# A change to a kernel

A Trainium2 kernel in raw Bass for eight cores. Each change is traced through the code before it is run; then its result is given, and at the end why.

## The inputs

From the reference program:

~~~python
kernel_name = 'mk_sandwich_d1_jaxref_r8_49f40a'
~~~

The reference program's inputs, by name, type and shape, before any split over the cores:

~~~text
L0_attn_x: float32 [8, 512, 128]
L0_attn_w_qkv: float32 [128, 6144]
L0_attn_w_out: float32 [1024, 128]
L0_ffn_router_W: float32 [128, 15]
L0_ffn_router_b: float32 [15]
L0_ffn_sW1: float32 [128, 128]
L0_ffn_sb1: float32 [128]
L0_ffn_sW2: float32 [128, 128]
L0_ffn_sb2: float32 [128]
L0_ffn_eW1: float32 [15, 128, 128]
L0_ffn_eb1: float32 [15, 128]
L0_ffn_eW2: float32 [15, 128, 128]
L0_ffn_eb2: float32 [15, 128]
~~~

## The kernel

This version passes the check below. Parts that the changes do not touch are left out, as marked.

~~~python
from contextlib import ExitStack
import concourse.bass as bass
from concourse import mybir
CORES = 8
P = 128
S, D = 512, 128
H = 8
NT = S // P
E = 15
EA = E + 1
EP = 16
TOPK = 3
# ... lines 13 to 18 left out
QKVS = dict(qu=0, ku=1, vu=2, q=3, k=4, v=5)
HALVES = [(0, NT // 2), (NT // 2, NT)]
# ... lines 21 to 29 left out
def runs_of(u):
    heads = [h for h, _ in UNITS[u]]
    return [(h, heads.index(h), heads.index(h) + heads.count(h)) for h in sorted(set(heads))]
# ... lines 33 to 100 left out
HALF_TILES = NT // 2
W1_PARTS = 4
def tile(t, to=None):
    return slice(t * P, (t + 1 if to is None else to) * P)
def castle_moe(nc, x, w_qkv, w_out, router_w, router_b, s_w1, s_b1, s_w2, s_b2, e_w1, e_b1, e_w2, e_b2, out):
    ALU, ACT, AX = mybir.AluOpType, mybir.ActivationFunctionType, mybir.AxisListType
    ctx = ExitStack()
    with ctx:
        def sb(name, shape, dt=F32):
            return ctx.enter_context(nc.sbuf_tensor(name, shape, dt))
        vu = sb("vu", [P, NT, H * D])
        hidden = vu[:, :, :].rearrange("p t n -> p (t n)").rearrange("p (e n) -> p e n", e=EA)
        vp_hi, vp_lo = sb("vp_hi", [P, NT - 1, H * D], F32R), sb("vp_lo", [P, NT - 1, H * D], F32R)
        MID_TILE, LAST_TILE = (hi - 1 for _, hi in HALVES)
# ... lines 115 to 145 left out
        wv_hi, wv_lo = sb("wv_hi", [P, H * D], F32R), sb("wv_lo", [P, H * D], F32R)
        wu_hi, wu_lo = sb("wu_hi", [P, H * D], F32R), sb("wu_lo", [P, H * D], F32R)
# ... lines 148 to 150 left out
        w_raw = dict(vu=work[:, 5 * 1024:6 * 1024], qu=work[:, 6 * 1024:7 * 1024], ku=vp_whole[MID_TILE][:, :],
                     q=vp_whole[LAST_TILE][:, :], k=w2_flat[:, 0:1024], v=w2_flat[:, 1024:2048])
        b1_raw, b1 = sb("b1_raw", [P, D]), sb("b1", [P, EA])
        b2 = sb("b2", [P, D])
        rw = sb("rw", [P, EP])
        rb = sb("rb", [P, E])
        ident, quarter = sb("ident", [P, P]), sb("quarter", [P, NT, P])
        x_in = sb("x_in", [P, NT, D])
        xn = sb("xn", [P, NT, D])
        x1n = xn
        xn_t, xn_hi, xn_lo = sb("xn_t", [P, S]), sb("xn_hi", [P, S], F32R), sb("xn_lo", [P, S], F32R)
        q_hi, q_lo, qu_t = sb("q_hi", [P, S], F32R), sb("q_lo", [P, S], F32R), sb("qu_t", [P, S])
        qu_hi, qu_lo = sb("qu_hi", [P, S], F32R), sb("qu_lo", [P, S], F32R)
        q_first = sb("q_first", [P, 2, P])
        neg_max, row_sum, row_inv = sb("neg_max", [P, NT]), sb("row_sum", [P, NT]), sb("row_inv", [P, NT])
        stats, mv = sb("stats", [P, NT, 6]), sb("mv", [P, NT, 2])
        var_eps, rstd, half_power = sb("var_eps", [P, NT]), sb("rstd", [P, NT]), sb("half_power", [P, NT])
        y_t, y_hi, y_lo = xn_t, qu_hi, qu_lo
        top, route_sum, route_inv = sb("top", [P, NT]), sb("route_sum", [P, NT]), sb("route_inv", [P, NT])
        N_MAX = 8
        logits, gates = sb("logits", [P, NT, E]), sb("gates", [P, NT, E + N_MAX - TOPK])
        top8, chosen, others = sb("top8", [P, NT, N_MAX]), sb("chosen", [P, NT, N_MAX]), sb("others", [P, NT, E + N_MAX - TOPK])
        cw, cw_t = qu_t[:, :].rearrange("p (t e) -> p t e", t=NT), sb("cw_t", [P, S])
        bank = [ctx.enter_context(nc.psum_tensor(f"bank{n}", [P, 512], F32)) for n in range(8)]
# ... lines 175 to 181 stand in the diff
        HID_BANK = [b_la, *b_rows]
        YE_BANK = [*b_pt, b_att]
        LAST_BANK = [b_u, b_q]
        b_tokens = [b_pt[1], b_q]
# ... lines 186 to 201 stand in the diff
            logits_made logits_shifted gates_exped route_step cw_ready
            cwt_made cwt_moved bias_made bias_moved hid_made hid_ready ye_made ye_added ye_weighed shared_added shared_joined ffn_normed ffn_centred result_ready tile_ready last_ye""".split()
        s = {n: ctx.enter_context(nc.semaphore(n)) for n in names + ["w_vu_right"] + ["w_" + n for n in QKVS]}
        def p_blocks(dst, src, u, slots):
            if len(slots) == 2 and len(runs_of(u)) == 2:
                at = p_place(u, slots[-1], 0) * P
                yield dst[:, at:at + 2 * P], src[:, 0:2 * P]
                return
            at = 0
            for c in sorted(slots):
                tiles, place = UNITS[u][c][1] + 1, p_place(u, c, 0)
                n = min(tiles, NT - 1)
                step = p_place(u, c, 1) - place
                first = min(place, P_TILES - step * n)
                blocks = dst[:, first * P:(first + step * n) * P].rearrange("p (j q) -> p j q", j=n)
                yield (blocks[:, :, (place - first) * P:(place - first + 1) * P],
                       src[:, at:at + n * P].rearrange("p (j q) -> p j q", j=n))
                at += tiles * P
        def by_head(queries, heads):
            return queries[:, :].rearrange("p (h n) -> p h n", h=heads)
        def of_heads(queries, c):
            return by_head(queries, 2)[:, :, tile(c)]
        def split_queries(u):
            heads = len(runs_of(u))
            return heads, S // heads - (P if first_slots(u) else 0)
        def row_place(u, n):
            c = rows_of(u)[n]
            w = (UNITS[u][c][1] + 1) * P
            at = n % 2 * S // 2 if short_rows(u) else 0
            return b_rows[n // 2 if short_rows(u) else n % 2][:, at:at + w]
        def p_bank(u, g):
            return (b_pt[0], b_pt[1], b_q, b_pt[0] if u == LAST else b_u)[g]
        block = ctx.enter_context(nc.Block())
        xv = x.rearrange("(t p) d -> p t d", p=P)
        ov = out.rearrange("(t p) d -> p t d", p=P)
        order = ["qu", "ku", "q", "k", "v"]
        products = [("mu", 0, 1), ("mq", 2, 3), ("wv", 4, None)]
# ... lines 239 to 245 stand in the diff
            at = QKVS["vu"] * 1024
            sp.dma_start(w_raw["vu"][:, columns(0)], w_qkv[:, at:at + 512]).then_inc(s["w_vu"], 16)
            sp.dma_start(w_raw["vu"][:, columns(1)], w_qkv[:, at + 512:at + 1024]).then_inc(s["w_vu_right"], 16)
            for n in order:
                sp.dma_start(w_raw[n], w_qkv[:, QKVS[n] * 1024:(QKVS[n] + 1) * 1024]).then_inc(s["w_" + n], 16)
            sp.dma_start(wo_raw[:, :, :], w_out.rearrange("(h p) n -> p h n", p=P)).then_inc(s["wo_loaded"], 16)
            sp.dma_start(w1_raw[:, 0:E, :], e_w1.rearrange("e d n -> d e n")).then_inc(s["ffn_loaded"], 16)
            sp.dma_start(w1_raw[:, E, :], s_w1).then_inc(s["ffn_loaded"], 16)
            sp.wait_ge(s["wt_made"], 2 * len(order))
            sp.dma_start(w2[:, 0:E, :], e_w2.rearrange("e d n -> d e n")).then_inc(s["ffn_loaded"], 16)
            sp.dma_start(w2[:, E, :], s_w2).then_inc(s["ffn_loaded"], 16)
            sp.wait_ge(s["pads_made"], 2)
            sp.dma_start(b1_raw[0:E, :], e_b1).then_inc(s["ffn_loaded"], 16)
            sp.dma_start(b1_raw[E:EA, :], s_b1.rearrange("(a n) -> a n", a=1)).then_inc(s["ffn_loaded"], 16)
            sp.dma_start(b2[0:E, :], e_b2).then_inc(s["ffn_loaded"], 16)
            sp.dma_start(b2[E:EA, :], s_b2.rearrange("(a n) -> a n", a=1)).then_inc(s["ffn_loaded"], 16)
            sp.dma_start(rw[:, 0:E], router_w).then_inc(s["ffn_loaded"], 16)
            sp.dma_start(rb[:, :], router_b.partition_broadcast(P)).then_inc(s["rb_loaded"], 16)
            lo, hi = HALVES[0]
            sp.wait_ge(s["result_ready"], 1)
            sp.dma_start(ov[:, lo:hi, :], result[:, lo:hi, :]).then_inc(s["stored"], 16)
            t = HALVES[1][0]
            sp.wait_ge(s["tile_ready"], 1)
            sp.dma_start(ov[:, t, :], result[:, t, :]).then_inc(s["stored"], 16)
            sp.wait_ge(s["stored"], 16 * 3)
        @block.gpsimd
        def _(pool):
# ... lines 273 to 310 left out
            def join_values(half):
                c = slice(half * 512, half * 512 + 512)
                pool.wait_ge(s["val_moved_v"], VALUES_V.index(8 + 2 * MID_TILE + half) + 1)
                g.tensor_tensor(vp_whole[MID_TILE][:, c], vp_hi[:, MID_TILE, c].bitcast(F32), vp_lo[:, MID_TILE, c].bitcast(F32), ALU.add)\
                    .then_inc(s["mid_made"], 1)
            def join_turned(n):
                t = tile(*HALVES[n])
                pool.wait_ge(s["ylo_made"], n + 1)
                g.tensor_tensor(y_t[:, t], y_hi[:, t].bitcast(F32), y_lo[:, t].bitcast(F32), ALU.add).then_inc(s["y_joined"], 1)
            def split_w1(part):
                pool.wait_ge(s["w1_hi_made"], part + 1)
                e = slice(part * EA // W1_PARTS, (part + 1) * EA // W1_PARTS)
                g.tensor_tensor(w1_lo[:, e, :], w1_raw[:, e, :], w1_hi[:, e, :].bitcast(F32), ALU.subtract)\
                    .then_inc(s["w1_lo_made"], 1)
            def add_shared(n, e):
                lo, hi = HALVES[n]
                k = SHARED_ORDER.index((n, e))
                pool.wait_ge(s["bias_moved"], n + 1)
                pool.wait_ge(s["ye_weighed"], HALF_TILES * (k + 1))
                if k:
                    pool.wait_ge(s["shared_added"], k)
                w = weighed[:, HALF_TILES * (k % 2):HALF_TILES * (k % 2 + 1), :]
                g.tensor_tensor(shared[:, lo:hi, :], shared[:, lo:hi, :], w, ALU.add).then_inc(s["shared_added"], 1)
            def make_result(n):
                lo, hi = HALVES[n]
                pool.wait_ge(s["rstd_made"], norms[0])
                for t in range(lo, hi):
                    last = g.tensor_scalar(normed[:, t, :], ffn[:, t, :], mv[:, t, 0:1], rstd[:, t:t + 1], ALU.subtract, ALU.mult)
# ... lines 339 to 354 stand in the diff
            for u in range(NU):
                unit(u)
                if u < 2:
                    join_values(u)
                elif u < 2 + W1_PARTS:
                    split_w1(u - 2)
                if u == 2:
                    pad_gates()
                if u == LAST:
                    join_turned(0)
            for stage, n, e in FFN_STEPS:
                if stage in ("att_stats", "x1_stats", "finish"):
                    inverse_root(*HALVES[n])
                elif stage == "x1_turned":
                    join_turned(n)
                elif stage == "result":
                    make_result(n)
                elif stage == "expert" and e in SHARED[n]:
                    add_shared(n, e)
        @block.tensor
        def _(pe):
            mm = nc.tensor.matmul
            def mm3(dst, a_hi, a_lo, c_hi, c_lo, start=True, stop=True, skip=False):
                mm(dst, a_lo, c_hi, start=start, stop=False, skip_group_check=skip)
                mm(dst, a_hi, c_lo, start=False, stop=False, skip_group_check=skip)
                return mm(dst, a_hi, c_hi, start=False, stop=stop, skip_group_check=skip)
            def value_group(k):
# ... lines 382 to 403 stand in the diff
                else:
                    pe.wait_ge(s["val_moved_a"], VALUES_A.index(k) + 1)
            def project(dst, hi_part, lo_part, u, made):
                for h, a, b in runs_of(u):
                    c, t = slice(h * D, (h + 1) * D), tile(UNITS[u][a][1], UNITS[u][b - 1][1] + 1)
                    last = mm3(dst[:, tile(a, b)], hi_part[:, c], lo_part[:, c], xn_hi[:, t], xn_lo[:, t])
                last.then_inc(s[made], 1)
            def project_u(u):
                project(b_u, mu_hi, mu_lo, u, "u_made")
            def project_q(u):
                project(b_q, mq_hi, mq_lo, u, "q_made")
            def lookahead_logits(u):
                pe.wait_ge(s["u_moved"], u + 1)
                if u:
                    pe.wait_ge(s["silu_made"], u)
                if len(runs_of(u)) == 1:
                    for c, (_, t) in enumerate(UNITS[u]):
                        last = mm(b_la[:, tile(c)], xn_t[:, tile(t)], qu_t[:, tile(c)], start=True, stop=True)
                else:
                    for c in range(HALF_TILES):
                        t = tile(UNITS[u][c][1])
                        last = mm3(of_heads(b_la, c), xn_hi[:, t], xn_lo[:, t], of_heads(qu_hi, c), of_heads(qu_lo, c))
                last.then_inc(s["quku_made"], 1)
            def lookahead_sum(u):
                pe.wait_ge(s["la_made"], u + 1)
                for c, (h, t) in enumerate(UNITS[u]):
                    last = mm(b_la[:, tile(c)], la_t[:, c, :], vu[:, t, h * D:(h + 1) * D], start=True, stop=True)
                last.then_inc(s["su_made"], 1)
            def score_row(u, n):
# ... lines 433 to 436 left out
                if c in first_slots(u):
                    last = mm(row_place(u, n), q_first[:, first_slots(u).index(c), :], xn_t[:, 0:w], start=True, stop=True)
                else:
                    last = mm3(row_place(u, n), q_hi[:, tile(c)], q_lo[:, tile(c)], xn_hi[:, 0:w], xn_lo[:, 0:w])
                last.then_inc(s["row_made"], 1)
            def transpose_rows(u, g):
                slots = groups_of(u)[g]
                pe.wait_ge(s["row_normed"], NT * u + rows_of(u).index(slots[-1]) + 1)
# ... lines 445 to 448 left out
                elif g == 3:
# ... lines 450 to 456 left out
            def attend(u, products):
                early, late = attends_of(u) if products else ([], [])
                for (h, a, b), j in products:
                    t = max(j, UNITS[u][a][1])
                    c0 = a + t - UNITS[u][a][1]
                    c, at = slice(h * D, (h + 1) * D), p_place(u, c0, j) * P
                    done = ((h, a, b), j) == late[-1] and u in HALF_DONE
                    if j == UNITS[u][b - 1][1]:
                        if j == MID_TILE:
                            pe.wait_ge(s["mid_made"], 2)
                        last = mm(b_att[:, tile(j)], vp_whole[j][:, c], p_last[u % 2][:, b // HALF_TILES - 1, :],
                                  start=False, stop=done, skip_group_check=True)
                    else:
                        last = mm3(b_att[:, tile(t, t + b - c0)], vp_hi[:, j, c], vp_lo[:, j, c],
# ... lines 471 to 474 left out
            def unit(u):
# ... lines 476 to 491 left out
                if u + 2 < NU:
                    project_u(u + 2)
# ... lines 494 to 507 left out
                if u == 0:
                    value_group(14)
                    value_group(15)
# ... lines 511 to 539 left out
            def router_logits(n):
                lo, hi = HALVES[n]
                pe.wait_ge(s["y_joined"], n + 1)
                for t in range(lo, hi):
                    last = mm(b_tail[n][:, t * EP:(t + 1) * EP], y_t[:, tile(t)], rw[:, :], start=True, stop=True)
# ... lines 545 to 552 left out
            def gate_bias(n):
                lo, hi = HALVES[n]
                pe.wait_ge(s["cwt_moved"], n + 1)
                pe.wait_ge(s["hid_ready"], HIDDEN_ORDER.index((n, E)) + 1)
                for t in range(lo, hi):
                    mm(b_tail[n][:, tile(t)], cw_t[:, tile(t)], b2[:, :], start=True, stop=False)
                    last = mm(b_tail[n][:, tile(t)], hidden[:, E, tile(t - lo)], w2[:, E, :], start=False, stop=True)
                last.then_inc(s["bias_made"], 1)
            def hidden_layer(n, e):
                lo, hi = HALVES[n]
                k, w = HIDDEN_ORDER.index((n, e)), (hi - lo) * P
                if e == E:
                    pe.wait_ge(s["ylo_made"], n + 1)
                    pe.wait_ge(s["w1_lo_made"], W1_PARTS)
# ... lines 567 to 570 left out
                mm3(HID_BANK[k % len(HID_BANK)][:, 0:w], w1_hi[:, e, :], w1_lo[:, e, :], y_hi[:, tile(lo, hi)], y_lo[:, tile(lo, hi)])\
                    .then_inc(s["hid_made"], 1)
            def output_layer(n, e):
                lo, hi = HALVES[n]
                k = EXPERT_ORDER.index((n, e))
                pe.wait_ge(s["hid_ready"], HIDDEN_ORDER.index((n, e)) + 1)
                if k >= len(YE_BANK):
                    before = EXPERT_ORDER[k - len(YE_BANK)]
                    if before in SHARED_ORDER:
                        pe.wait_ge(s["ye_weighed"], HALF_TILES * (SHARED_ORDER.index(before) + 1))
                    else:
                        pe.wait_ge(s["ye_added"], HALF_TILES * (OWN_ORDER.index(before) + 1))
                if (n, e) == EXPERT_ORDER[-1]:
                    pe.wait_ge(s["bias_moved"], len(HALVES))
                    for t, b in enumerate(LAST_BANK):
                        mm(b[:, tile(t)], hidden[:, e, tile(t)], w2[:, e, :], start=True, stop=True).then_inc(s["last_ye"], 1)
                    return
                for t in range(hi - lo):
                    last = mm(YE_BANK[k % len(YE_BANK)][:, tile(t)], hidden[:, e, tile(t)], w2[:, e, :], start=True, stop=True)
                last.then_inc(s["ye_made"], 1)
            def ffn_step(stage, n, e):
                if stage == "att_tokens":
                    att_tokens(n)
                elif stage == "x1_turned":
                    x1_turned(n)
                elif stage == "logits":
                    router_logits(n)
                elif stage == "gates_turned":
                    gates_turned(n)
                elif stage == "gate_bias":
                    gate_bias(n)
                elif stage == "hidden":
                    hidden_layer(n, e)
                elif stage == "expert":
                    output_layer(n, e)
            def turn_weights(k):
                m, half = k // 2, k % 2
# ... lines 608 to 613 stand in the diff
                last.then_inc(s["wt_made"], 1)
            def multiply_weights(k):
                _, left, right = products[k // 2]
                half = k % 2
                pe.wait_ge(s["wt_moved_v" if half else "wt_moved_a"], (left if right is None else right) + 1)
                if right is None:
                    pe.wait_ge(s["wo_loaded"], 16)
                if k < 2:
                    wait_values(VALUE_BANK.index(PRODUCT_BANK[k]))
                elif k < 4:
                    pe.wait_ge(s["prod_lo"], k - 1)
                for n in range(4):
                    h = half * 4 + n
                    rhs = wo_raw[:, h, :] if right is None else w_t[:, right, h * D:(h + 1) * D]
                    last = mm(bank[PRODUCT_BANK[k]][:, tile(n)], w_t[:, left, h * D:(h + 1) * D], rhs, start=True, stop=True)
                last.then_inc(s["prod_made"], 1)
            pe.wait_ge(s["zeros_made"], 1)
            def warm(n):
                for _ in range(n):
                    mm(b_att[:, 0:P], p_last[0][:, 0, :], p_last[0][:, 0, :], start=True, stop=True)
            warm(WARM_UP)
            pe.wait_ge(s["consts_made"], N_CONSTS)
            for n, (lo, hi) in enumerate(HALVES):
                warm(KEEP_WARM[n])
                pe.wait_ge(s["xn_ready"], n + 1)
                for t in range(lo, hi):
                    last = nc.tensor.transpose(XT_BANK[n][:, tile(t)], xn[:, t, :], ident[:, :])
                last.then_inc(s["xt_made"], 1)
# ... lines 642 to 672 stand in the diff
            lookahead_sum(0)
            project_u(1)
            for k in range(12, 14):
                value_group(k)
            pe.wait_ge(s["ffn_loaded"], 16 * 9)
            nc.tensor.transpose(b_pt[0][:, 0:P], b1_raw[:, :], ident[:, :]).then_inc(s["b1_made"], 1)
            for u in range(NU):
                unit(u)
            early, late = attends_of(NU - 1)
            pe.wait_ge(s["pt_moved"], GROUP0[NU] - 1)
            attend(NU - 1, early)
            for todo in LAST_UNIT_STEPS[-1]:
                ffn_step(*todo)
            pe.wait_ge(s["pt_moved"], GROUP0[NU])
            attend(NU - 1, late)
            for todo in FFN_STEPS:
                ffn_step(*todo)
        @block.scalar
        def _(act):
            a = nc.scalar.activation
            def move_values(k):
                act.wait_ge(s["val_made"], k + 1)
                t, half = value_place(k)
                c = columns(half)
                if k < 8:
                    a(vu[:, t, c], value_bank(k)[:, :], ACT.Copy).then_inc(s["val_moved_a"], 1)
                elif k < 14:
                    a(vp_hi[:, t, c], value_bank(k)[:, :], ACT.Copy).then_inc(s["val_hi"], 1)
                else:
                    a(vp_whole[LAST_TILE][:, c], value_bank(k)[:, :], ACT.Copy).then_inc(s["val_moved_a"], 1)
            def move_u(u):
                act.wait_ge(s["u_made"], u + 1)
                if len(runs_of(u)) == 1:
                    a(qu_t[:, :], b_u[:, :], ACT.Copy).then_inc(s["u_moved"], 1)
                else:
                    a(qu_hi[:, :], b_u[:, :], ACT.Copy).then_inc(s["uhi_made"], 1)
            def q_high(u):
                act.wait_ge(s["q_made"], u + 1)
                heads, split = split_queries(u)
                if split < S // heads:
                    a(q_first[:, 0:heads, :], by_head(b_q, heads)[:, :, 0:P], ACT.Copy)
                a(by_head(q_hi, heads)[:, :, S // heads - split:], by_head(b_q, heads)[:, :, S // heads - split:], ACT.Copy)\
                    .then_inc(s["qhi_made"], 1)
            def tanh_logits(u):
                act.wait_ge(s["quku_made"], u + 1)
                a(b_la[:, :], b_la[:, :], ACT.Tanh, scale=0.5).then_inc(s["tanh_la"], 1)
# ... lines 719 to 727 left out
            def p_high(u, g):
                act.wait_ge(s["pt_made"], GROUP0[u] + g + 1)
                tiles = sum(UNITS[u][c][1] + 1 for c in groups_of(u)[g])
                for c in groups_of(u)[g]:
                    if UNITS[u][c][1] == UNITS[u][-1][1]:
                        a(p_last[u % 2][:, (c + 1) // HALF_TILES - 1, :], p_bank(u, g)[:, tile(tiles - 1)], ACT.Copy)
                for dst, src in p_blocks(p_hi[u % 2], p_bank(u, g), u, groups_of(u)[g]):
                    last = a(dst, src, ACT.Copy)
                last.then_inc(s["pt_hi"], 1)
            def att_moved(n):
                t = tile(*HALVES[n])
                act.wait_ge(s["att_made"], n + 1)
                a(att_t[:, t], b_att[:, t], ACT.Copy).then_inc(s["att_moved"], 1)
            def y_high(n):
                t = tile(*HALVES[n])
                act.wait_ge(s["yt_made"], n + 1)
                a(y_hi[:, t], b_tail[n][:, t], ACT.Copy).then_inc(s["yhi_made"], 1)
            def unit(u):
                for n in range(NT):
                    exp_row(u, n)
                    if n == 0 and u + 1 < NU:
                        tanh_logits(u + 1)
                    if n == 1 and u + 2 < NU:
                        move_u(u + 2)
# ... lines 752 to 756 left out
                if u == 0:
                    move_values(15)
# ... lines 759 to 767 left out
            def w1_high(part):
                e = slice(part * EA // W1_PARTS, (part + 1) * EA // W1_PARTS)
                act.wait_ge(s["ffn_loaded"], 16 * 9)
                a(w1_hi[:, e, :], w1_raw[:, e, :], ACT.Copy).then_inc(s["w1_hi_made"], 1)
# ... lines 772 to 775 left out
            def move_gates(n):
                t = tile(*HALVES[n])
                act.wait_ge(s["cwt_made"], n + 1)
                a(cw_t[:, t], b_tail[n][:, t], ACT.Copy).then_inc(s["cwt_moved"], 1)
            def relu(n, e):
                lo, hi = HALVES[n]
                k, w = HIDDEN_ORDER.index((n, e)), (hi - lo) * P
                act.wait_ge(s["hid_made"], k + 1)
                a(hidden[:, e, 0:w], HID_BANK[k % len(HID_BANK)][:, 0:w], ACT.Relu, bias=b1[:, e:e + 1]).then_inc(s["hid_ready"], 1)
            def weigh_expert(n, e):
                lo, hi = HALVES[n]
                k, ye = SHARED_ORDER.index((n, e)), EXPERT_ORDER.index((n, e))
# ... lines 788 to 791 left out
                for t in range(lo, hi):
                    a(weighed[:, HALF_TILES * (k % 2) + t - lo, :], YE_BANK[ye % len(YE_BANK)][:, tile(t - lo)], ACT.Copy,
                      scale=cw[:, t, e:e + 1]).then_inc(s["ye_weighed"], 1)
            def move_bias(n):
                lo, hi = HALVES[n]
                act.wait_ge(s["bias_made"], n + 1)
                a(shared[:, lo:hi, :], b_tail[n][:, tile(lo, hi)].rearrange("p (t n) -> p t n", n=D), ACT.Copy).then_inc(s["bias_moved"], 1)
            def ffn_step(stage, n, e):
                if stage == "att_moved":
                    att_moved(n)
                elif stage == "x1_turned":
                    y_high(n)
                elif stage == "exp_gates":
                    exp_gates(n)
                elif stage == "gates_turned":
                    move_gates(n)
                elif stage == "hidden":
                    relu(n, e)
                elif stage == "gate_bias":
                    move_bias(n)
                elif stage == "expert" and e in SHARED[n]:
                    weigh_expert(n, e)
            def move_weights(k):
                act.wait_ge(s["wt_made"], k + 1)
                a(w_t[:, k // 2, 0:512], bank[4 + k % 4][:, :], ACT.Copy).then_inc(s["wt_moved_a"], 1)
            def product_high(k):
                act.wait_ge(s["prod_made"], k + 1)
                hi = prod_dst[products[k // 2][0]][0]
                a(hi[:, (k % 2) * 512:(k % 2) * 512 + 512], bank[PRODUCT_BANK[k]][:, :], ACT.Copy,
                  scale=1.0 if k >= 4 else SCALE).then_inc(s["prod_hi"], 1)
            def value_weights_high(half):
                act.wait_ge(s["w_vu_right" if half else "w_vu"], 16)
                a(wu_hi[:, columns(half)], w_raw["vu"][:, columns(half)], ACT.Copy).then_inc(s["wu_hi_made"], 1)
            def turned_high(n):
# ... lines 826 to 854 stand in the diff
            move_u(1)
            for k in range(12, 14):
                move_values(k)
            act.wait_ge(s["b1_made"], 1)
            a(b1[:, :], b_pt[0][:, 0:EA], ACT.Copy).then_inc(s["b1_moved"], 1)
            act.wait_ge(s["consts_made"], N_CONSTS)
            for u in range(NU):
                unit(u)
            for todo in LAST_UNIT_STEPS[-1] + FFN_STEPS:
                ffn_step(*todo)
            t = HALVES[1][1] - 1
            act.wait_ge(s["tile_ready"], HALF_TILES)
            act.dma_start(ov[:, t, :], result[:, t, :]).then_inc(s["stored"], 16)
        @block.vector
        def _(dve):
            v = nc.vector
            norms, summed, steps = [0], [0], [0]
            def row_sums(tiles, lo, hi, wait_tile=None):
                norms[0] += 1
                for t in range(lo, hi):
                    if wait_tile:
                        wait_tile(t)
                    v.bn_stats(stats[:, t, :], tiles(t)).then_inc(s["stats_made"], 1)
                    summed[0] += 1
            def row_variances(lo, hi):
# ... lines 880 to 884 left out
                v.tensor_scalar(var_eps[:, lo:hi], mv[:, lo:hi, 1], EPS, None, ALU.add).then_inc(s["var_made"], 1)
# ... lines 886 to 888 left out
            def normalise(dst, tiles, lo, hi, rooted=None):
                dve.wait_ge(s["rstd_made"], rooted or norms[0])
                for t in range(lo, hi):
                    last = v.tensor_scalar(dst[:, t, :], tiles(t), mv[:, t, 0:1], rstd[:, t:t + 1], ALU.subtract, ALU.mult)
# ... lines 893 to 895 left out
            def att_tile(t):
                return b_tokens[t // HALF_TILES][:, tile(t)]
# ... lines 898 to 901 left out
            def low_part(dst, src, hi):
                return v.tensor_tensor(dst, src, hi.bitcast(F32), ALU.subtract)
            def move_values(k):
                dve.wait_ge(s["val_made"], k + 1)
                t, half = value_place(k)
                c = columns(half)
                v.tensor_copy(vu[:, t, c] if k < 8 else vp_whole[LAST_TILE][:, c], value_bank(k)[:, :]).then_inc(s["val_moved_v"], 1)
            def value_low(k):
                dve.wait_ge(s["val_hi"], k - 7)
                t, half = value_place(k)
                c = columns(half)
                low_part(vp_lo[:, t, c], value_bank(k)[:, :], vp_hi[:, t, c]).then_inc(s["val_moved_v"], 1)
            def p_low(u, g):
                dve.wait_ge(s["pt_hi"], GROUP0[u] + g + 1)
                slots = groups_of(u)[g]
                for (dst, src), (hi, _) in zip(p_blocks(p_lo[u % 2], p_bank(u, g), u, slots), p_blocks(p_hi[u % 2], p_bank(u, g), u, slots)):
                    last = low_part(dst, src, hi)
                last.then_inc(s["pt_moved"], 1)
            def q_low(u):
                dve.wait_ge(s["qhi_made"], u + 1)
                heads, split = split_queries(u)
                low_part(*(by_head(q, heads)[:, :, S // heads - split:] for q in (q_lo, b_q, q_hi))).then_inc(s["qlo_made"], 1)
            def u_low(u):
                if len(runs_of(u)) == 2:
                    dve.wait_ge(s["uhi_made"], sum(len(runs_of(w)) == 2 for w in range(u + 1)))
                    low_part(qu_lo[:, :], b_u[:, :], qu_hi[:, :]).then_inc(s["u_moved"], 1)
            def lookahead(u):
                dve.wait_ge(s["tanh_la"], u + 1)
                v.scalar_tensor_tensor(la_t[:, :, :], b_la[:, :].rearrange("p (t q) -> p t q", q=P), 1.0,
                                       quarter[:, :, :], ALU.add, ALU.mult).then_inc(s["la_made"], 1)
            def silu(u):
                dve.wait_ge(s["tanh_made"], u + 1)
                v.scalar_tensor_tensor(diag[u % 2], tanh_su[:, :, :], 1.0, b_la[:, :].rearrange("p (t q) -> p t q", q=P),
                                       ALU.subtract, ALU.mult).then_inc(s["silu_made"], 1)
            def max_row(u, n):
# ... lines 937 to 939 left out
                v.tensor_tensor_reduce(out=probs(u, c), in0=row_place(u, n), in1=neg_silu[u % 2][:, c, S - w:S],
                                       scale=-1.0, scalar=BIG, op0=ALU.add, op1=ALU.min,
# ... lines 942 to 949 left out
            def att_normalise(n):
# ... lines 951 to 953 left out
                v.tensor_tensor(x1[:, lo:hi, :], normed[:, lo:hi, :], x_in[:, lo:hi, :], ALU.add).then_inc(s["x1_ready"], 1)
# ... lines 955 to 962 left out
            def y_low(n):
                t = tile(*HALVES[n])
                dve.wait_ge(s["yhi_made"], n + 1)
                low_part(y_lo[:, t], b_tail[n][:, t], y_hi[:, t]).then_inc(s["ylo_made"], 1)
            def unit(u):
# ... lines 968 to 983 left out
                else:
# ... lines 985 to 1000 left out
                    if u == 0:
                        move_values(14)
# ... lines 1003 to 1025 left out
            def shift_logits(n):
# ... lines 1027 to 1031 left out
                step(v.tensor_tensor(logits[:, lo:hi, :], raw, rb[:, :].unsqueeze(1).to_broadcast(wide), ALU.add))
# ... lines 1033 to 1035 left out
                v.tensor_tensor(logits[:, lo:hi, :], logits[:, lo:hi, :], top[:, lo:hi].unsqueeze(2).to_broadcast(wide),
                                ALU.subtract).then_inc(s["logits_shifted"], 1)
            def softmax_gates(n):
                lo, hi = HALVES[n]
                dve.wait_ge(s["gates_exped"], n + 1)
                step(v.tensor_reduce(route_sum[:, lo:hi], gates[:, lo:hi, 0:E], AX.X, ALU.add))
# ... lines 1042 to 1045 left out
            def top_gates(n):
# ... lines 1047 to 1058 left out
                v.tensor_tensor(cw[:, lo:hi, 0:E], gates[:, lo:hi, 0:E], others[:, lo:hi, 0:E], ALU.subtract).then_inc(s["cw_ready"], 1)
            def add_expert(n, e):
                lo, hi = HALVES[n]
                k, ye = OWN_ORDER.index((n, e)), EXPERT_ORDER.index((n, e))
# ... lines 1063 to 1068 left out
                for t in range(lo, hi):
# ... lines 1070 to 1075 left out
                    else:
# ... lines 1077 to 1080 left out
                        last = v.scalar_tensor_tensor(ffn[:, t, :], made, weight, ffn[:, t, :], ALU.mult, ALU.add)
                    last.then_inc(s["ye_added"], 1)
            def wait_added(n, t):
                dve.wait_ge(s["ye_added"], HALF_TILES * (done[0] - 1) + t - HALVES[n][0] + 1)
            def add_shared(n):
                dve.wait_ge(s["shared_added"], sum(len(experts) for experts in SHARED[:n + 1]))
                for t in range(*HALVES[n]):
                    wait_added(n, t)
                    v.tensor_tensor(ffn[:, t, :], shared[:, t, :], ffn[:, t, :], ALU.add).then_inc(s["shared_joined"], 1)
                joined.append((n, done[0]))
            def finish(n):
# ... lines 1092 to 1094 left out
                if n:
                    for t in range(lo, hi):
                        last = v.tensor_scalar(normed[:, t, :], ffn[:, t, :], mv[:, t, 0:1], None, ALU.subtract)
# ... lines 1098 to 1100 left out
                    for t in range(lo, hi):
                        v.scalar_tensor_tensor(result[:, t, :], normed[:, t, :], rstd[:, t:t + 1], x1[:, t, :], ALU.mult, ALU.add)\
                            .then_inc(s["tile_ready"], 1)
            joined, done = [], [0]
            def ffn_step(stage, n, e):
                if stage == "logits":
                    shift_logits(n)
                elif stage == "gates":
                    softmax_gates(n)
                elif stage == "top_gates":
                    top_gates(n)
                elif stage == "att_stats":
                    att_stats(n)
                elif stage == "att_normalise":
                    att_normalise(n)
                elif stage == "x1_stats":
                    x1_stats(n)
                elif stage == "x1_normalise":
                    x1_normalise(n)
                elif stage == "x1_turned":
                    y_low(n)
                elif stage == "expert" and e not in SHARED[n]:
                    add_expert(n, e)
                    done[0] += 1
                elif stage == "add_shared":
                    add_shared(n)
                elif stage == "finish":
                    finish(n)
            def move_weights(k):
                dve.wait_ge(s["wt_made"], k + 1)
                v.tensor_copy(w_t[:, k // 2, 512:1024], bank[4 + k % 4][:, :]).then_inc(s["wt_moved_v"], 1)
            def product_low(k):
                dve.wait_ge(s["prod_hi"], k + 1)
                hi, lo = prod_dst[products[k // 2][0]]
                c = slice((k % 2) * 512, (k % 2) * 512 + 512)
                v.scalar_tensor_tensor(lo[:, c], bank[PRODUCT_BANK[k]][:, :], 1.0 if k >= 4 else SCALE,
                                       hi[:, c].bitcast(F32), ALU.mult, ALU.subtract).then_inc(s["prod_lo"], 1)
            v.memset(p_last[0][:, 0, :], 0.0).then_inc(s["zeros_made"], 1)
            dve.wait_ge(s["x_loaded"], 16)
            for lo, hi in HALVES:
                row_stats(x_tile, lo, hi)
            for n, (lo, hi) in enumerate(HALVES):
                normalise(xn, x_tile, lo, hi, n + 1).then_inc(s["xn_ready"], 1)
            def turned_low(n):
                t = tile(*HALVES[n])
                dve.wait_ge(s["xhi_made"], n + 1)
# ... lines 1147 to 1171 stand in the diff
            dve.wait_ge(s["consts_made"], N_CONSTS)
            value_low(8)
            lookahead(0)
            for k in range(9, 11):
                value_low(k)
            dve.wait_ge(s["silu_zeroed"], 1)
            silu(0)
            for k in range(11, 13):
                value_low(k)
            for u in range(NU):
                unit(u)
            for todo in sum(LAST_UNIT_STEPS[len(groups_of(LAST)) - 1:], []) + FFN_STEPS:
                ffn_step(*todo)
INS = ["x", "w_qkv", "w_out", "router_W", "router_b", "sW1", "sb1", "sW2", "sb2", "eW1", "eb1", "eW2", "eb2"]
def kernel(**inputs):
    import numpy as np
    import concourse.bacc as bacc
    from concourse.bass_utils import run_bass_kernel_spmd
    nc = bacc.Bacc("TRN2", target_bir_lowering=False, num_devices=CORES)
    arrays, args = {}, []
    for n in INS:
        a = np.ascontiguousarray(inputs[("L0_attn_" if n in INS[:3] else "L0_ffn_") + n])
        arrays[f"in_{n}"] = a
# ... lines 1195 to 1200 left out
~~~

## The check

Each version is built for the chip and then run in the instruction-level simulator with its race detector on. The run must end, and the outputs must be finite and agree with the reference within bounds. A version can fail by a data race, a semaphore race, a deadlock, NaN or inf, wrong values, a read of memory that it has not written, or a refusal by the build. The simulator fills memory that was never written with NaN and refuses most reads of bytes that still belong to an earlier tile.

## Change 1, to the kernel above

~~~diff
--- before.py
+++ after.py
@@ -175,7 +175,8 @@
         b_att, b_q, b_u, b_la = bank[0], bank[1], bank[2], bank[3]
         b_rows, b_pt = bank[4:6], bank[6:8]
         N_VALUES = 16
-        VALUE_BANK = [0, 2, 3, 0, 1, 0, 1, 0, 7, 0, 4, 5, 1, 7, 6, 0]
+        VALUE_BANK = [0, 2, 3, 4, 1, 0, 7, 0, 7, 0, 4, 5, 1, 7, 6, 0]
+        N_PLAIN = HALF_TILES
         VALUES_V = [1, 3, 5, 7] + list(range(8, 15))
         VALUES_A = [0, 2, 4, 6, 15]
         XT_BANK = [b_q, b_pt[1]]
@@ -186,16 +187,14 @@
         b_tail = [b_u, b_q]
         def value_place(k):
             return (k % 4, k // 4) if k < 8 else (k % 8 // 2, k % 2)
-        def columns(half, part=None):
-            if part is None:
-                return slice(half * 512, half * 512 + 512)
-            return slice(half * 512 + part * 256, half * 512 + part * 256 + 256)
+        def columns(half):
+            return slice(half * 512, half * 512 + 512)
         def value_bank(k):
             return bank[VALUE_BANK[k]]
         names = """zeros_made pads_made cw_padded x_loaded wo_loaded ffn_loaded rb_loaded consts_made stored
-            wt_made wt_moved_a wt_moved_v prod_made prod_hi prod_lo wu_hi_made wu_lo_v wu_lo_p w1_hi_made w1_lo_made
+            wt_made wt_moved_a wt_moved_v prod_made prod_hi prod_lo wu_hi_made wu_lo_made w1_hi_made w1_lo_made
             mid_made silu_zeroed b1_made b1_moved
-            xn_ready xt_made xhi_made xlo_made xt_whole val_made val_hi val_moved_a val_moved_v
+            xn_ready xt_made xhi_made xlo_made xt_moved val_made val_hi val_moved_a val_moved_v
             q_made u_made qhi_made qlo_made u_moved uhi_made quku_made tanh_la la_made su_made tanh_made silu_made silu_masked
             row_made row_maxed row_exped inv_made row_normed pt_made pt_hi pt_moved att_made att_moved atok_made
             stats_made mv_made var_made rstd_made att_normed x1_ready x1n_ready yt_made yhi_made ylo_made y_joined
@@ -239,7 +238,7 @@
         PRODUCT_BANK = [2, 3, 2, 3, 6, 7]
         prod_dst = dict(mu=(mu_hi, mu_lo), mq=(mq_hi, mq_lo), wv=(wv_hi, wv_lo))
         N_CONSTS = 8
-        WARM_UP, KEEP_WARM = 9, (7, 3, 3)
+        WARM_UP, KEEP_WARM = 9, (3, 2, 1)
         @block.sync
         def _(sp):
             sp.dma_start(x_in[:, :, :], xv).then_inc(s["x_loaded"], 16)
@@ -339,16 +338,8 @@
                 last.then_inc(s["ffn_normed"], 1)
                 pool.wait_ge(s["ffn_normed"], 1)
                 g.tensor_tensor(result[:, lo:hi, :], normed[:, lo:hi, :], x1[:, lo:hi, :], ALU.add).then_inc(s["result_ready"], 1)
-            def value_weights_low(half):
-                c = columns(half, 1)
-                pool.wait_ge(s["wu_hi_made"], half + 1)
-                g.tensor_tensor(wu_lo[:, c], w_raw["vu"][:, c], wu_hi[:, c].bitcast(F32), ALU.subtract).then_inc(s["wu_lo_p"], 1)
             for lo, hi in HALVES:
                 inverse_root(lo, hi)
-            value_weights_low(0)
-            value_weights_low(1)
-            pool.wait_ge(s["xlo_made"], 2)
-            g.tensor_tensor(xn_t[:, :], xn_hi[:, :].bitcast(F32), xn_lo[:, :].bitcast(F32), ALU.add).then_inc(s["xt_whole"], 1)
             pool.wait_ge(s["prod_made"], 2 * len(products))
             g.memset(silu_zeros, 0.0).then_inc(s["silu_zeroed"], 1)
             mask_silu(0)
@@ -382,22 +373,40 @@
                 before = [n for n in range(k) if VALUE_BANK[n] == VALUE_BANK[k]]
                 if before:
                     wait_values(before[-1])
-                if k in (0, 2):
-                    pe.wait_ge(s["xlo_made"], k // 2 + 1)
-                if k in (0, 4):
-                    pe.wait_ge(s["wu_lo_v"], k // 4 + 1)
-                    pe.wait_ge(s["wu_lo_p"], k // 4 + 1)
                 if k == 8:
                     pe.wait_ge(s["prod_lo"], 2 * len(products))
                 if k == 12:
                     pe.wait_ge(s["qlo_made"], 1)
                 if k == 14:
                     pe.wait_ge(s["b1_moved"], 1)
-                hi, lo = ((wu_hi, wu_lo), (wv_hi, wv_lo))[k // 8]
                 t, half = value_place(k)
                 c = columns(half)
-                mm3(value_bank(k)[:, :], xn_hi[:, tile(t)], xn_lo[:, tile(t)], hi[:, c], lo[:, c])\
-                    .then_inc(s["val_made"], 1)
+                if k < N_PLAIN:
+                    pe.wait_ge(s["xt_moved"], 1)
+                    pe.wait_ge(s["w_vu"], 16)
+                    mm(value_bank(k)[:, :], xn_t[:, tile(t)], w_raw["vu"][:, c], start=True, stop=True).then_inc(s["val_made"], 1)
+                elif k < 8:
+                    value_high(k)
+                    value_rest(k)
+                else:
+                    mm3(value_bank(k)[:, :], xn_hi[:, tile(t)], xn_lo[:, tile(t)], wv_hi[:, c], wv_lo[:, c])\
+                        .then_inc(s["val_made"], 1)
+            def value_high(k):
+                t, half = value_place(k)
+                c = columns(half)
+                pe.wait_ge(s["xhi_made"], len(HALVES))
+                if value_bank(k) is XT_BANK[0]:
+                    pe.wait_ge(s["xlo_made"], 1)
+                if value_bank(k) is XT_BANK[1]:
+                    pe.wait_ge(s["xt_moved"], 2)
+                pe.wait_ge(s["wu_hi_made"], half + 1)
+                mm(value_bank(k)[:, :], xn_hi[:, tile(t)], wu_hi[:, c], start=True, stop=False)
+                pe.wait_ge(s["xlo_made"], len(HALVES))
+                mm(value_bank(k)[:, :], xn_lo[:, tile(t)], wu_hi[:, c], start=False, stop=False)
+            def value_rest(k):
+                t, half = value_place(k)
+                pe.wait_ge(s["wu_lo_made"], half + 1)
+                mm(value_bank(k)[:, :], xn_hi[:, tile(t)], wu_lo[:, columns(half)], start=False, stop=True).then_inc(s["val_made"], 1)
             def wait_values(k):
                 if k in VALUES_V:
                     pe.wait_ge(s["val_moved_v"], VALUES_V.index(k) + 1)
@@ -608,6 +617,8 @@
                 pe.wait_ge(s["w_" + order[m]], 16)
                 if k >= 4:
                     pe.wait_ge(s["wt_moved_a" if k % 2 == 0 else "wt_moved_v"], (k - 4) // 2 + 1)
+                elif 4 + k in VALUE_BANK[:8]:
+                    wait_values(VALUE_BANK.index(4 + k))
                 for n in range(4):
                     c = (half * 4 + n) * D
                     last = nc.tensor.transpose(bank[4 + k % 4][:, tile(n)], w_raw[order[m]][:, c:c + D], ident[:, :])
@@ -642,31 +653,33 @@
             warm(KEEP_WARM[2])
             for k in range(4):
                 value_group(k)
+            value_high(4)
+            wait_values(0)
+            value_high(5)
+            value_rest(4)
+            value_rest(5)
+            value_group(6)
             for k in range(4):
                 turn_weights(k)
-            value_group(4)
+            value_group(7)
             multiply_weights(0)
-            value_group(5)
             multiply_weights(1)
             for k in range(4, 8):
                 turn_weights(k)
-            value_group(6)
             multiply_weights(2)
             multiply_weights(3)
-            turn_weights(8)
-            turn_weights(9)
-            value_group(7)
+            for k in range(8, 10):
+                turn_weights(k)
+            pe.wait_ge(s["prod_lo"], 3)
+            project_u(0)
             multiply_weights(4)
             multiply_weights(5)
-            pe.wait_ge(s["prod_lo"], 3)
-            project_u(0)
-            wait_values(6)
+            wait_values(4)
             pe.wait_ge(s["prod_lo"], 4)
             project_q(0)
-            value_group(8)
-            pe.wait_ge(s["xt_whole"], 1)
+            pe.wait_ge(s["xt_moved"], len(HALVES))
             lookahead_logits(0)
-            for k in range(9, 12):
+            for k in range(8, 12):
                 value_group(k)
             wait_values(6)
             wait_values(7)
@@ -826,29 +839,34 @@
                 t = tile(*HALVES[n])
                 act.wait_ge(s["xt_made"], n + 1)
                 a(xn_hi[:, t], XT_BANK[n][:, t], ACT.Copy).then_inc(s["xhi_made"], 1)
-            value_weights_high(0)
+            def turned_whole(n):
+                t = tile(*HALVES[n])
+                act.wait_ge(s["xt_made"], n + 1)
+                a(xn_t[:, t], XT_BANK[n][:, t], ACT.Copy).then_inc(s["xt_moved"], 1)
+            turned_whole(0)
             turned_high(0)
             turned_high(1)
+            value_weights_high(0)
+            move_values(0)
+            turned_whole(1)
             value_weights_high(1)
-            move_values(0)
-            move_values(2)
+            for k in range(2, 8, 2):
+                move_values(k)
             move_weights(0)
             move_weights(2)
-            move_values(4)
             product_high(0)
             product_high(1)
             move_weights(4)
             move_weights(6)
-            move_values(6)
             product_high(2)
             product_high(3)
             move_weights(8)
+            move_u(0)
             product_high(4)
             product_high(5)
-            move_u(0)
             q_high(0)
+            tanh_logits(0)
             move_values(8)
-            tanh_logits(0)
             for k in range(9, 12):
                 move_values(k)
             tanh_sums(0)
@@ -1147,25 +1165,25 @@
                 low_part(xn_lo[:, t], XT_BANK[n][:, t], xn_hi[:, t]).then_inc(s["xlo_made"], 1)
             def value_weights_low(half):
                 dve.wait_ge(s["wu_hi_made"], half + 1)
-                c = columns(half, 0)
-                low_part(wu_lo[:, c], w_raw["vu"][:, c], wu_hi[:, c]).then_inc(s["wu_lo_v"], 1)
-            value_weights_low(0)
+                c = columns(half)
+                low_part(wu_lo[:, c], w_raw["vu"][:, c], wu_hi[:, c]).then_inc(s["wu_lo_made"], 1)
             turned_low(0)
             turned_low(1)
+            value_weights_low(0)
+            move_values(1)
             value_weights_low(1)
-            move_values(1)
             move_values(3)
+            move_values(5)
             move_weights(1)
             move_weights(3)
+            move_values(7)
             product_low(0)
-            move_values(5)
             product_low(1)
             move_weights(5)
             move_weights(7)
             product_low(2)
             product_low(3)
             move_weights(9)
-            move_values(7)
             product_low(4)
             product_low(5)
             q_low(0)
~~~

### Trace

1. Hunks in order.
 - `VALUE_BANK` changes entries 3, 5 and 6 to banks 4, 0 and 7 (entry 4 stays bank 1); `N_PLAIN = HALF_TILES` = 2.
 - `columns` loses `part`; `wu_lo_v`/`wu_lo_p` become `wu_lo_made`, `xt_whole` becomes `xt_moved`.
 - `KEEP_WARM` shrinks.
 - Pool loses its quarter of `wu_lo` and the write of `xn_t`.
 - `value_group` splits: plain fp32 for k<2, `value_high`/`value_rest` for 2..7, `mm3` from 8.
 - `turn_weights` gains a wait for k<4 (banks 4 to 7).
 - The PE preamble is reordered.
 - ACT gains `turned_whole` (writes `xn_t` from banks 1 and 7) and a new order.
 - DVE makes all of `wu_lo` and has a new order.

2. Plain groups. k=0 is tile 0, half 0, bank 0; k=1 is tile 1, half 0, bank 2. `pe.wait_ge(s["xt_moved"], 1)` covers `turned_whole(0)`, which writes `xn_t[:, tile(0, 2)]`, exactly tiles 0 and 1. `w_vu` at 16 covers `columns(0)`, the only half read. Both operands are fp32 in SBUF and the output is 512 fp32, one bank. Bank 0 was written before only by `warm` on the same engine. Closed.

3. Split groups 2 and 3. Bank 3 and bank 4, tiles 2 and 3, half 0. `value_high` waits `xhi_made` 2, `wu_hi_made` 1, then `xlo_made` 2; `value_rest` waits `wu_lo_made` 1. The sum is hi·hi + lo·hi + hi·lo, the same three products as `mm3`. The first has `start=True`, the last `stop=True` and the single `val_made` increment.

4. Groups 4 and 5 interleave. Could the open groups destroy each other's partial sums? Group 4 is in bank 1, group 5 in bank 0. The Trainium skill's PSUM page gives the region cleared by a first matmul as one 2 KiB bank, so the two are separate. `value_rest(4)` precedes `value_rest(5)`, so `val_made` reaches 5 then 6 in index order. Group 5 reuses bank 0 after `wait_values(0)`: `VALUES_A.index(0)+1` = 1, met by `move_values(0)`.

5. Bank 1 also holds the first transposes. Its readers are `turned_whole(0)`, `turned_high(0)` and `turned_low(0)`. `value_high(4)` waits `xhi_made` 2 and `xlo_made` 1; `xt_moved` 1 was already waited on by group 0. All three readers are covered. Bank 7, group 6: `xhi_made` 2, `xt_moved` 2 and the earlier `xlo_made` 2 cover all three readers. The `is` tests compare elements of the one `bank` list, so they fire.

6. Group 7, bank 0: `before` is [0, 5], so `wait_values(5)` asks `val_moved_v` >= 3. DVE's order 1, 3, 5 reaches 3 at group 5. Closed.

7. `turn_weights`. k=0: bank 4, `VALUE_BANK.index(4)` = 3, `val_moved_v` >= 2, met by moves 1 and 3. k=1 and k=2 use banks 5 and 6, absent from the first eight entries. k=3: bank 7, index 6, `val_moved_a` >= 4, met by moves 0, 2, 4, 6, which ACT runs before `move_weights(0)`. Later k wait on the copy four steps earlier.

8. Products and projections.
 - `multiply_weights(0)`: bank 2, index 1, `val_moved_v` >= 1. `multiply_weights(1)`: bank 3, index 2, `val_moved_a` >= 2. Products 2 and 3 wait `prod_lo` 1 and 2.
 - `project_u(0)` into bank 2 follows `prod_lo` 3, which ends product 2 and includes both `mu` halves.
 - Products 4 and 5 use banks 6 and 7; `wt_moved_a` 5 and `wt_moved_v` 5 imply the earlier copies of k=6 and k=7.
 - `project_q(0)` into bank 1 follows `wait_values(4)` (`val_moved_a` 3) and `prod_lo` 4.
 - Lookahead logits into bank 3 follow the same `prod_lo` 4.

9. Values 8 to 13. Bank 7 (k=8): `wait_values(6)` and `prod_lo` 6 free it of value and product 5. Bank 0 (k=9): `val_moved_v` 4. Banks 4 and 5 (k=10, 11): turned weights 8 and 9 were copied before products 4 and 5 could issue. Bank 1 (k=12): `wait_values(4)` and `qlo_made` 1. Bank 7 (k=13): the low copy of 8. Closed.

10. Deadlock? ACT: whole(0), high(0), high(1), `wu_hi` 0, move 0, whole(1), `wu_hi` 1, moves 2, 4, 6. Move 0 needs only plain group 0, which needs only whole(0) and the load. DVE: low(0), low(1), `wu_lo` 0, move 1, `wu_lo` 1, moves 3, 5. Move 1 needs plain group 1. PE group 2 needs `wu_lo` 0, already issued ahead of move 1; group 4 needs `wu_hi` 1 and `wu_lo` 1, which need no later group. Then PE turns 0 to 3, group 7, product 0; DVE copies weights 1 and 3, moves 7, then takes product low 0: the same order.
 Later, ACT's `move_u(0)` stands between weight copy 8 and `product_high(4)`; PE places `project_u(0)` between turn 9 and product 4. It waits `prod_lo` 3, which DVE reaches before `move_weights(9)`. `tanh_logits(0)` precedes `move_values(8)` on ACT, as logits precede group 8 on PE. No cycle.

11. Reads of bank 7 by two engines. `turned_low(1)` on DVE waits `xhi_made` 2, and ACT's `turned_whole(1)` waits only `xt_made` 2. Is that a conflict? No semaphore orders these two reads, and the PSUM page says that even two reads collide if simultaneous. ACT first runs `value_weights_high(0)` over 512 columns and `move_values(0)`, which waits for a matmul group; DVE has two 256-column subtractions. By cost the DVE read ends well before. Neither access writes, so no data order is broken; a collision needs actual overlap, which this order makes unlikely. It remains a residual risk.

12. `xn_t` and removed Pool work. `lookahead_logits(0)` waits `xt_moved` 2, so both halves are written before tiles 2 and 3 are read. Pool's later `y_t` write to the same bytes waits `ylo_made`, far down the chain from those PE reads. `wu_lo` is now written over all of `columns(half)` by DVE, and `wu_lo_made` stands before each read. The plain groups add a PE read of `w_raw["vu"]`; Pool's `silu_zeros` memset waits `prod_made` 6, and matmuls finish in program order, so that read is over. Other reuse of that region stands in left-out lines. No SBUF buffer is added.

13. Weighing: every bank reuse and count checked closes, and the engine orders agree. The riskiest new access is `turned_whole(1)` reading bank 7 beside `turned_low(1)`; PE's reuse of that bank is closed by `pe.wait_ge(s["xt_moved"], 2)` and the `xlo_made` wait, while the two reads are kept apart only by the ACT work in front. The forecast is a pass.

Verdict before the run: it passes the check (chance of passing: 86 in 100).

### Result

The version failed with a data race.

~~~text
PsumBankConflict: PSUM bank conflict (core 0): Activation READ(bank7) and the earlier DVE READ(bank7) both use PSUM bank 7, partitions 0-31, and nothing orders them: the earlier instruction is DVE instruction #17 and engine Activation is only synchronized with DVE instructions through #15.
Prior Instruction I-1706 : DVE TensorTensor wait:S[xhi_made]>=2 out=[dt.float32r@xn_lo_set+256:[[512, 128], [1, 256]]] in=[dt.float32@bank7_set+256:[[512, 128], [1, 256]], dt.float32@xn_hi_set+256:[[512, 128], [1, 256]]] op=AluOpType.subtract  update:S[xlo_made]++1
Current Instruction I-1300 : ACT Activation wait:S[xt_made]>=2 out=[dt.float32@xn_t_set+256:[[512, 128], [1, 256]]] in=[dt.float32@bank7_set+256:[[512, 128], [1, 256]], 0, 1, 0] func=ActivationFunctionType.Copy  update:S[xt_moved]++1
~~~

## Trying a fix

Step 11 found it: DVE instruction #17 is `turned_low(1)` reading bank 7, the Activation read is `turned_whole(1)` behind `xt_made` >= 2, and Activation knows DVE only through #15. The repair must order the reads; a wait for `xlo_made` 2 does, keeping Activation's order.

~~~diff
--- before.py
+++ after.py
@@ -849,4 +849,5 @@
             value_weights_high(0)
             move_values(0)
+            act.wait_ge(s["xlo_made"], len(HALVES))
             turned_whole(1)
             value_weights_high(1)
~~~

`xlo_made` reaches 2 only when `turned_low(1)` has completed, so Activation's read of bank 7 follows it. DVE needs only `xhi_made` 2, which `turned_high(1)` gives earlier on Activation, so no cycle arises. Bank 1 needs nothing: `turned_whole(0)` precedes `turned_high(0)`, whose count gates `turned_low(0)`. The remaining risk is a second fault hidden behind the first, perhaps in left-out lines that reuse the work region. Chance of passing: 88 in 100.

The patched version passed the check.

The run confirms that the added wait orders the two reads and that no second fault shows in the check; the patched version was not run on a chip. It is a real cure. It gives up the overlap of those reads and also holds the later ACT work behind the DVE read. Placing `turned_whole(1)` before `turned_high(1)` would order them without a wait, as half 0 does, but that was not tried.

## Why change 1 failed

Reads on two engines of one PSUM bank and quadrant need an order, even though neither writes. The Trainium skill's PSUM page reports that simultaneous ScalarE and VectorE reads raise an error and mostly return wrong data, so on a chip the data would be at risk whenever the reads overlap (not run). Before the change Pool built `xn_t` from SBUF, so the turned bank had no such third reader.

The trace in hindsight. Step 11 went wrong after finding the exact pair. It wrote "No semaphore orders these two reads", then dismissed the fault: "a collision needs actual overlap, which this order makes unlikely." Estimated durations cannot stand in for ordering. Its remark that neither access writes does not help either, since the rule it cites counts read against read.

The printed code settled it. `move_values(0)` leads to plain group 0, whose waits are `xt_moved` 1 and `w_vu`; neither needs `turned_low(1)`. DVE could therefore be delayed past all the ACT work named in the step.

Step 5 was right that PE's reuse of bank 7 waits for all three readers, but that orders PE after them, not the readers among themselves. Step 13 repeated the error: "kept apart only by the ACT work in front" is the finding of a race, not a reason to forecast a pass.

Step 1 also miscounted, without bearing on the fault. Entry 5 of `VALUE_BANK` was already bank 0, so only entries 3 and 6 change. Pool loses 256 of every 512 columns of `wu_lo`, which is half of it and not a quarter. The new wait in `turn_weights` takes effect only for k=0 and k=3, on banks 4 and 7, as step 7 works out.

To carry over. When a change adds an access to a PSUM bank, look for an order, through semaphores and engine order, between it and every access by another engine to the same 32-partition quadrant of that bank, reads against reads included. If only estimated time separates them, forecast a bank conflict.
